# A change to a kernel

A Trainium2 kernel in raw Bass. Each change is traced through the code before it is run; then its result is given, and at the end why.

## The inputs

From the reference program:

~~~python
kernel_name = 'mk_prb_d1_jaxref_r8_5cb91b'
~~~

The reference program's inputs, by name, type and shape:

~~~text
L0_attn_x: float32 [16, 256, 128]
L0_attn_Wq: float32 [128, 128]
L0_attn_bq: float32 [128]
L0_attn_Wk: float32 [128, 128]
L0_attn_bk: float32 [128]
L0_attn_Wv: float32 [128, 128]
L0_attn_bv: float32 [128]
L0_attn_Wo: float32 [128, 128]
L0_attn_bo: float32 [128]
L0_attn_rel_k: float32 [257, 8]
L0_attn_rel_v: float32 [257, 8]
L0_ffn_W1: float32 [512, 128]
L0_ffn_b1: float32 [512]
L0_ffn_W2: float32 [128, 512]
L0_ffn_b2: float32 [128]
~~~

## The kernel

This version passes the check below. Parts that the changes do not touch are left out, as marked.

~~~python
import math
from contextlib import ExitStack
import numpy as np
import concourse.bass as bass
from concourse import mybir
F32 = mybir.dt.float32
F16 = mybir.dt.float16
BF16 = mybir.dt.bfloat16
U32 = mybir.dt.uint32
ALU = mybir.AluOpType
ACT = mybir.ActivationFunctionType
X_AXIS = mybir.AxisListType.X
B, S, D = 16, 256, 128
H = 16
HD = D // H
M = 128
NREL = 2 * M + 1
FF = 4 * D
P = 128
TOK = B * S
KH = S // P
FT = FF // P
G, HH = 4, 4
PARTS = 3
KR = PARTS * 32
QN = 32
NQB = S // QN
J, Q0 = 4, 8
BG = B // 8
UNITS = B
COLS = H * QN
CH = 4
NCH = TOK // (CH * P)
VD = HH * HD
VC = 2 * VD
RC = PARTS * HD
QH = QN // 2
LO = COLS // 2
REL_PARTS = (4,) * 8
EW = 2 * S - J
ESTART = EW - S
PAD = S - 1 - M
NU = 2 * S - P
LN_EPS = 1e-5
Q_EPS = 1e-5
SCALE = 1.0 / math.sqrt(HD)
def wait(eng, sem, value):
    if isinstance(value, int) and value <= 0:
        return
    eng.wait_ge(sem, value)
def layer_kernel(nc, x, wqT, bq, wkT, bk, wvT, bv, woT, bo, rel_kT, rel_v, w1T, b1, w2T, b2, out):
    ctx = ExitStack()
    with ctx:
        def sb(name, shape, dt):
            return ctx.enter_context(nc.sbuf_tensor(name, shape, dt))
        def sem(name):
            return ctx.enter_context(nc.semaphore(name))
        q_dram = nc.dram_tensor("q_dram", (2, D, TOK), F16, kind="Internal").ap()
        qr_dram = nc.dram_tensor("qr_dram", (2, D, TOK), F16, kind="Internal").ap()
        relv_dram = nc.dram_tensor("relv_dram", (2 * S, HD), F32, kind="Internal").ap()
        y_dram = nc.dram_tensor("y_dram", (P, TOK // P, D), F32, kind="Internal").ap()
        rel_dram = nc.dram_tensor("rel_dram", (BG * NQB, G, 2, 4, 32, P), F32, kind="Internal").ap()
# ... lines 63 to 65 left out
        hmask = sb("hmask", [P, HH], F32)
# ... lines 67 to 74 left out
        attT = sb("attT", [P, B, S], F32)
        xr = sb("xr", [P, BG, S, HD], F32)
        big = sb("big", [P, 2 * 8 * KH * COLS], F32)
        probs = big[:, :].bitcast(F16).rearrange("p (s x k b c) -> p s x k b c", s=2, x=2, b=8, k=KH)
        at = [0]
        def carve(shape, dt=F32):
            n = int(np.prod(shape)) * (2 if dt == F16 else 4) // 4
            v = big[:, at[0]:at[0] + n]
            at[0] += n
            assert at[0] <= 2 * 8 * KH * COLS
            if dt == F16:
                v = v.bitcast(F16)
            if len(shape) == 1:
                return v
            names = " ".join("abcd"[:len(shape)])
            return v.rearrange(f"p ({names}) -> p {names}", **{c: n for c, n in zip("abcd", shape)})
# ... lines 91 to 103 left out
        def in_xr(n, dt=F32):
            words = n * (2 if dt == F16 else 4) // 4
            piece = xr_flat[:, place[0]:place[0] + words]
            place[0] += words
            return piece.bitcast(F16) if dt == F16 else piece
# ... lines 109 to 137 left out
        own = sb("own", [P, 2, D], F32)
# ... lines 139 to 141 left out
        ps_s = ctx.enter_context(nc.psum_tensor("ps_s", [P, 2, KH, COLS], F32))
        ps_t = ctx.enter_context(nc.psum_tensor("ps_t", [P, 512], F32))
        ps_o = ctx.enter_context(nc.psum_tensor("ps_o", [P, 512], F32))
        ps_r = ctx.enter_context(nc.psum_tensor("ps_r", [P, 512], F32))
        ps_y = ctx.enter_context(nc.psum_tensor("ps_y", [P, 512], F32))
# ... lines 147 to 154 left out
def query_source(t, s, bg):
    return t.rearrange("s (h d) (a n c) -> s a h d n c", d=HD, a=BG, n=NQB)[1 if s == 2 else 0, bg]
def load_rel_queries(eng, v, qb, bg):
    for s in range(PARTS):
        src = query_source(v["qr_dram"], s, bg)
        for k in range(4):
            rows = slice(32 * s + HD * k, 32 * s + HD * k + HD)
            own = src.rearrange("h d n c -> d h n c")[:, :, bass.ds(qb, 1), 64 * k:64 * k + 64][:, :, 0, :]
            eng.dma_start(v["qrel"][rows, :, k, :], own).then_inc(v["qrel_in"], 16)
def load_queries(eng, v, qb, bg):
    for s in range(PARTS):
        src = query_source(v["q_dram"], s, bg)
        for k in range(4):
            rows = slice(32 * s + HD * k, 32 * s + HD * k + HD)
            own = src.rearrange("(g k) d n c -> k d g n c", k=HH)[k, :, :, bass.ds(qb, 1), :][:, :, 0, :]
            eng.dma_start(v["qbd"][rows, bg, :, k, :], own).then_inc(v["q_in"][bg], 16)
def stack_keys(eng, v, i, signal):
    cols = bass.ds(i * (2 * CH * P), 2 * CH * P)
    for g in range(G):
        for s, part in enumerate(("k_hi", "k_lo", "k_hi")):
            eng.dma_start(v["kst"][32 * s:32 * s + 32, g, cols], v[part][32 * g:32 * g + 32, cols]).then_inc(signal, 16)
def save_rest(eng, v, i, signal):
    own = bass.ds(i * (2 * CH), 2 * CH)
    eng.dma_start(v["y_dram"][:, own, :], v["x_sb"][:, own, :]).then_inc(signal, 16)
def save_natural(eng, v, i):
    bg, part = i // BG, i % BG
    for s in range(2):
        dst = v["q_dram"][s].rearrange("p (a n x c) -> a x p n c", a=BG, n=NQB, x=2)[bg, part]
        eng.dma_start(dst, v["q_nat"][i][:, s, :, :, :].rearrange("p n b q -> p n (b q)")).then_inc(v["nat_out"][i % 2], 16)
def save_queries(eng, v, bg, s):
    src = (v["q_hi"], v["q_lo"])[s]
    eng.dma_start(v["qr_dram"][s].rearrange("p (a m c) -> a p m c", a=BG, m=NQB * J)[bg],
                  src.rearrange("p (m a c) -> p m a c", a=BG, m=NQB * J)[:, :, bg, :]).then_inc(v["q_out"][bg], 16)
def down_part(nc, v, bank, fs, hid_used):
    for f in fs:
        for t in range(CH):
            for x in range(2):
                ins = nc.tensor.matmul(bank[:, P * t:P * t + P], v["hid"][:, x, f, P * t:P * t + P],
                                       v["w16"][:, 1, P * f:P * f + P], start=(f == 0 and x == 0 and t == 0),
                                       stop=False, skip_group_check=True)
        if hid_used is not None:
            ins.then_inc(hid_used, 1)
def add_bias(nc, v, bank, which):
    return nc.tensor.matmul(bank.rearrange("p (t n) -> p t n", t=CH), v["pick"][0:64, :],
                            v["bhl"][0:64, which, :].rearrange("p (o n) -> p o n", o=1).to_broadcast([64, CH, D]),
                            start=False, stop=True, skip_group_check=True)
def pair_words(v, x, q, n):
    src = v["qrel"][:, :, :, :].rearrange("p h j c -> p (h j c)").bitcast(U32).rearrange("p (m x q) -> p x q m", m=H * J, x=4)
    dst = v["by_q_room"][0:KR, :].bitcast(U32).rearrange("p (x q m) -> p x q m", x=4, q=Q0)
    return src[:, x, q:q + n, :], dst[:, x, q:q + n, :]
def half_pair(nc, v, x, half):
    src, dst = pair_words(v, x, Q0 // 2 * half, Q0 // 2)
    nc.gpsimd.tensor_copy(dst, src).then_inc(v["by_q_ready"], 1)
def build_first(nc, v):
# ... lines 209 to 219 left out
    identf, identb, negid, hmask, wv_by_d = v["identf"], v["identb"], v["negid"], v["hmask"], v["wv_by_d"]
    ps_s, ps_t, ps_o, ps_r, ps_y = v["ps_s"], v["ps_t"], v["ps_o"], v["ps_r"], v["ps_y"]
    ps_f = ps_s[:, 1, 1, :]
    E_CHUNK, GV_CHUNKS, BY_Q_CHUNK = 2, (3, 4, 5), 6
    GROUPS = ((0,), (1,), (2, 3), (4, 5), (6, 7))
    ctx = ExitStack()
    with ctx:
        def sem(name):
            return ctx.enter_context(nc.semaphore(name))
# ... lines 229 to 246 left out
        def tiles(c, n=CH):
            return slice(c * n, c * n + n)
        def third(j):
            return slice(NU // 3 * j, NU // 3 * j + NU // 3)
        def natural(t):
            return t.rearrange("p (b n q) -> p n b q", b=2, q=QN)
        def group_of(c):
            return [g for g, members in enumerate(GROUPS) if c in members][0]
# ... lines 255 to 282 left out
            def queries(i):
                sp.wait_ge(nat_hi_ready, 2 * i + 2)
                sp.wait_ge(nat_lo_ready, 2 * i + 2)
                save_natural(sp, v, i)
            def keys(i):
                sp.wait_ge(klo_ready, 2 * i + 2)
                stack_keys(sp, v, i, kst_in)
            def rest(i):
                sp.wait_ge(y_ready, 2 * i + 2)
                save_rest(sp, v, i, y_out)
# ... lines 293 to 321 left out
            def copy_xT(c):
                act.wait_ge(xnT_ready, c + 1)
                wait(act, v_ready, c - 1)
                nc.scalar.activation(xT[:, c % 2, :], ps_t[:, :], ACT.Copy).then_inc(xT_ready, 1)
                nc.scalar.activation(xT16[:, c % 2, 0, :], ps_t[:, :], ACT.Copy).then_inc(xhi_ready, 1)
            def hidden(c, f):
                act.wait_ge(h_ready, c * FT + f + 1)
                wait(act, hlo_ready[1 - f // 2], FT // 2 * (c + f // 2 - 1) + f % 2 + 1)
                nc.scalar.activation(hf[:, f % 2, :], ps_s[:, 0, f % 2, :], ACT.Relu, bias=bcol[:, 2 + f:3 + f])
                wait(act, hid_used, (c - 1) * FT + f + 1)
                nc.scalar.activation(hid[:, 0, f, :], ps_s[:, 0, f % 2, :], ACT.Relu,
                                     bias=bcol[:, 2 + f:3 + f]).then_inc(hhi_ready, 1)
            def query_high(c):
                act.wait_ge(q_ready, c + 1)
                if c == 2:
                    act.wait_ge(w1_ready, 1)
                    act.wait_ge(w2_ready, 1)
                if c == 6:
                    act.wait_ge(nat_out[1], 32)
                    act.wait_ge(qhi_ready, 4)
                    act.wait_ge(qlo_ready, 4)
                nc.scalar.activation(q_nat[c // 2][:, 0, :, 2 * (c % 2):2 * (c % 2) + 2, :], natural(ps_o[:, :]),
                                     ACT.Identity, bias=bcol[:, 0:1]).then_inc(nat_hi_ready, 1)
            def normalize(c):
                act.wait_ge(rstd_ready, group_of(c) + 1)
                wait(act, xnT_ready, c - 1)
                for t in range(CH):
                    last = nc.scalar.activation(xn[:, c % 2, t, :], x_sb[:, c * CH + t, :], ACT.Identity,
                                                bias=shift[:, c % 2, t:t + 1], scale=rstd[:, c % 2, t:t + 1])
                last.then_inc(xn_ready, 1)
# ... lines 352 to 382 left out
        def _(pool):
# ... lines 384 to 387 left out
            nc.gpsimd.affine_select(out=identf[:, :], in_=identf[:, :], compare_op=ALU.not_equal, fill=1.0, base=0,
                                    pattern=[[-1, P]], channel_multiplier=1).then_inc(ident_ready, 1)
            pool.wait_ge(ones_ready, 2)
            def inverse_deviation(g):
                members = GROUPS[g]
                pool.wait_ge(var_ready, g + 1)
                own = slice(members[0] % 2, members[0] % 2 + len(members))
                nc.gpsimd.tensor_tensor(rstd[:, own, :].rearrange("p a t -> p (a t)"),
                                        vare[:, own, :].rearrange("p a t -> p (a t)"),
                                        neghalf[:, 0:CH * len(members)], ALU.pow).then_inc(power_ready, 1)
                pool.wait_ge(power_ready, g + 1)
                nc.gpsimd.tensor_tensor(shift[:, own, :].rearrange("p a t -> p (a t)"),
                                        mv[:, own, :, :].rearrange("p a t n -> p (a t) n")[:, :, 0],
                                        rstd[:, own, :].rearrange("p a t -> p (a t)"), ALU.mult).then_inc(rstd_ready, 1)
            def residues(part, s, c):
                pool.wait_ge((nat_hi_ready, nat_lo_ready)[s], c + 1)
                own = part.rearrange("p (n j x q y) -> p n j x q y", n=NQB, j=J, x=B // 2, y=2)[:, :, :, c, :, :]
                for b in range(2):
                    ins = nc.gpsimd.tensor_copy(own[:, :, :, :, b],
                                                q_nat[c // 2][:, s, :, 2 * (c % 2) + b, :].rearrange("p n (q j) -> p n j q", j=J))
                return ins
            def hidden_low(c, f):
                pool.wait_ge(hhi_ready, c * FT + f + 1)
                nc.gpsimd.tensor_tensor(hid[:, 1, f, :], hf[:, f % 2, :], hid[:, 0, f, :], ALU.subtract).then_inc(hlo_ready[0], 1)
            nc.gpsimd.memset(v["qbd"][:, :, :, :, :].rearrange("p s g h c -> p (s g h c)").bitcast(F32), 0.0).then_inc(zero_q, 1)
# ... lines 413 to 415 left out
            for c in range(NCH):
# ... lines 417 to 425 left out
                if c == E_CHUNK:
                    pool.wait_ge(qlo_ready, c + 1)
                    pool.wait_ge(e_hi_ready, 1)
                    nc.gpsimd.tensor_tensor(e4[32:64, :], eraw[32:64, :], e4[32:64, :], ALU.subtract).then_inc(v["e_ready"], 1)
                    pool.wait_ge(v["e_ready"], 1)
                if c in GV_CHUNKS:
                    j = GV_CHUNKS.index(c)
                    pool.wait_ge(gv_hi_ready, j + 1)
                    nc.gpsimd.tensor_tensor(gv[:, third(j), 2 * HD:RC], gvraw[:, third(j), :], gv[:, third(j), 0:HD], ALU.subtract)
                if c == BY_Q_CHUNK:
                    pool.wait_ge(v["qrel_in"], 16 * PARTS * 4)
                    pool.wait_ge(nat_out[0], 32)
                    for part in range(2):
                        half_pair(nc, v, 0, part)
        @block.vector
        def _(dve):
            done = [0]
            def step(ins):
                done[0] = done[0] + 1
                ins.then_inc(dve_step, 1)
                dve.wait_ge(dve_step, done[0])
            def sums(c):
                for t in range(CH):
                    last = nc.vector.bn_stats(stats[:, c % 2, t, :], x_sb[:, c * CH + t, :])
                return last
            def variance(g, last):
                step(last)
                own = slice(GROUPS[g][0] % 2, GROUPS[g][0] % 2 + len(GROUPS[g]))
                st, m = (t[:, own, :, :].rearrange("p a t n -> p (a t) n") for t in (stats, mv))
                nc.vector.tensor_tensor(m[:, :, 0], st[:, :, 1], st[:, :, 4], ALU.add)
                nc.vector.tensor_tensor(m[:, :, 1], st[:, :, 1], st[:, :, 4], ALU.subtract)
                step(nc.vector.tensor_tensor(m[:, :, 2], st[:, :, 2], st[:, :, 5], ALU.add))
                nc.vector.tensor_scalar(m[:, :, 0], m[:, :, 0], -0.5, None, ALU.mult)
                nc.vector.tensor_scalar(m[:, :, 2], m[:, :, 2], 1.0 / D, LN_EPS, ALU.mult, ALU.add)
                step(nc.vector.tensor_tensor(m[:, :, 1], m[:, :, 1], m[:, :, 1], ALU.mult))
                nc.vector.scalar_tensor_tensor(out=vare[:, own, :].rearrange("p a t -> p (a t)"), in0=m[:, :, 1], scalar=0.25,
                                               in1=m[:, :, 2], op0=ALU.mult, op1=ALU.add).then_inc(var_ready, 1)
            def low_input(c):
                dve.wait_ge(xhi_ready, c + 1)
                nc.vector.tensor_tensor(xT16[:, c % 2, 1, :], ps_t[:, :], xT16[:, c % 2, 0, :], ALU.subtract).then_inc(xlo_ready, 1)
            def query_low(c):
                dve.wait_ge(nat_hi_ready, c + 1)
                for b in range(2):
                    hi, lo = (q_nat[c // 2][:, s, :, 2 * (c % 2) + b, :] for s in range(2))
                    ins = nc.vector.scalar_tensor_tensor(
                        out=lo, in0=ps_o[:, S * b:S * b + S].rearrange("p (n q) -> p n q", q=QN),
                        scalar=bcol[:, 0:1], in1=hi, op0=ALU.add, op1=ALU.subtract)
                ins.then_inc(nat_lo_ready, 1)
            def add_hidden(c):
                dve.wait_ge(f_ready, c + 1)
                nc.vector.tensor_tensor(x_sb[:, tiles(c), :], ps_f.rearrange("p (t n) -> p t n", t=CH),
                                        x_sb[:, tiles(c), :], ALU.add).then_inc(y_ready, 1)
            def hidden_low(c, f):
                dve.wait_ge(hhi_ready, c * FT + f + 1)
                nc.vector.tensor_tensor(hid[:, 1, f, :], hf[:, f % 2, :], hid[:, 0, f, :],
                                        ALU.subtract).then_inc(hlo_ready[1], 1)
            def key_low(c):
                dve.wait_ge(khi_ready, c + 1)
                nc.vector.scalar_tensor_tensor(
                    out=k_lo[:, tiles(c, CH * P)], in0=ps_r[:, :], scalar=bcol[:, 1:2],
                    in1=k_hi[:, tiles(c, CH * P)], op0=ALU.add, op1=ALU.subtract).then_inc(klo_ready, 1)
            def values(c):
                dve.wait_ge(v_ready, c + 1)
                v4 = ps_y[:, :].rearrange("p (t g e) -> p t g e", t=CH, g=G)
                v_hi = v_sb[:, tiles(c), :, 0:VD]
                nc.vector.tensor_copy(v_hi, v4).then_inc(v_copied, 1)
                dve.wait_ge(v_copied, 2 * c + 1)
                nc.vector.tensor_tensor(v_sb[:, tiles(c), :, VD:VC], v4, v_hi, ALU.subtract).then_inc(v_copied, 1)
# ... lines 494 to 511 left out
            def ternary(w, signal):
                step(nc.vector.tensor_scalar(wneg[:, w, :], w1_sb[:, w, :], wthr[:, 2 + w:3 + w], None, ALU.is_lt))
                nc.vector.scalar_tensor_tensor(out=w16[:, w, :], in0=w1_sb[:, w, :], scalar=wthr[:, w:w + 1],
                                               in1=wneg[:, w, :], op0=ALU.is_gt, op1=ALU.subtract).then_inc(signal, 1)
# ... lines 516 to 530 left out
            def next_sums(c):
                if c == 0:
                    dve.wait_ge(x_in[2], 16)
                    sums(2)
                if c == 1:
                    dve.wait_ge(x_in[3], 16)
                if c + 3 < NCH:
                    last = sums(c + 3)
                    if c % 2 == 0:
                        variance(group_of(c + 3), last)
            for c in range(NCH):
# ... lines 542 to 554 left out
                if c == 0:
                    ternary(1, w2_ready)
                    dve.wait_ge(pad_in, 32)
                    mid = PAD + M
                    nc.vector.tensor_copy(eraw[:, 0:mid], rcol[:, 0:1].to_broadcast([KR, mid])).then_inc(pads_ready, 1)
                    nc.vector.tensor_copy(eraw[:, mid:], rcol[:, 1:2].to_broadcast([KR, EW - mid])).then_inc(pads_ready, 1)
        @block.tensor
        def _(pe):
            def transpose(c):
                pe.wait_ge(xn_ready, c + 1)
                wait(pe, xlo_ready, c)
                for t in range(CH):
                    ins = nc.tensor.transpose(ps_t[:, P * t:P * t + P], xn[:, c % 2, t, :], identf[:, :])
                ins.then_inc(xnT_ready, 1)
            def up(c, f):
                wait(pe, hhi_ready, c * FT + f - 1)
                for x in range(2):
                    ins = nc.tensor.matmul(ps_s[:, 0, f % 2, :], w16[:, 0, P * f:P * f + P], xT16[:, c % 2, x, :],
                                           start=(x == 0), stop=(x == 1))
                ins.then_inc(h_ready, 1)
            def down(c, f):
                if f == 0:
                    wait(pe, y_ready, c)
                pe.wait_ge(hlo_ready[f // 2], FT // 2 * c + f % 2 + 1)
                down_part(nc, v, ps_f, (f,), hid_used)
            pe.wait_ge(ones_ready, 2)
            pe.wait_ge(wabs_ready, 1)
            nc.tensor.matmul(ps_f[:, 0:2], onesf, wabs[:, :], start=True, stop=True).then_inc(gamma_ready, 1)
            pe.wait_ge(ident_ready, 1)
            transpose(0)
            pe.wait_ge(w_in, 48)
            for c in range(NCH):
                pe.wait_ge(xT_ready, c + 1)
                wait(pe, nat_lo_ready, c)
                nc.tensor.matmul(ps_o[:, :], wqkv[:, 0, :], xT[:, c % 2, :], start=True, stop=True).then_inc(q_ready, 1)
                if c == 0:
                    pe.wait_ge(w1_ready, 1)
# ... lines 592 to 605 left out
                up(c, 3)
                wait(pe, klo_ready, c)
                nc.tensor.matmul(ps_r[:, :], wqkv[:, 1, :], xT[:, c % 2, :], start=True, stop=True).then_inc(k_ready, 1)
                if c < NCH - 1:
                    transpose(c + 1)
                wait(pe, v_copied, 2 * c)
                if c == 0:
                    pe.wait_ge(wv_ready, 1)
# ... lines 614 to 618 left out
def build_main(nc, v):
    q_out, nat_out = v["q_out"], v["nat_out"]
    kst, e4, qbd, qrel, qrel_by_q, v_sb, gv, probs = v["kst"], v["e4"], v["qbd"], v["qrel"], v["qrel_by_q"], v["v_sb"], v["gv"], v["probs"]
    s0, p32, rT, land, rrden, wo_sb = v["s0"], v["p32"], v["rT"], v["land"], v["rrden"], v["wo_sb"]
    attT, mx, mcol, rel_dram = v["attT"], v["mx"], v["mcol"], v["rel_dram"]
    own, hmask = v["own"], v["hmask"]
    identb, negid = v["identb"], v["negid"]
    ps_s, ps_o, ps_r, ps_y = v["ps_s"], v["ps_o"], v["ps_r"], v["ps_y"]
    ps_tb = v["ps_t"][:, 0:COLS // 2].bitcast(BF16).rearrange("p (g n) -> p g n", g=G)
    PIECE = 8 * QN // 4
    NDMA = PARTS * 4
    LOADS = G
    HALVES = (((2, 1), (3, 0)), ((3, 1),), (), (), ((0, 0),), ((0, 1),), ((1, 0), (1, 1)), ((2, 0),))
    y_dram, out, ps_t = v["y_dram"], v["out"], v["ps_t"]
    OUT_PARTS = [(bg, qh) for qh in range(KH) for bg in range(BG)]
    NT = TOK // P
# ... lines 635 to 638 left out
    ALL = NQB * UNITS
    ctx = ExitStack()
    with ctx:
        def sem(name):
            return ctx.enter_context(nc.semaphore(name))
# ... lines 644 to 657 left out
        exp_ready, pv_ready, own_ready, out_summed = sem("exp_ready"), sem("pv_ready"), sem("own_ready"), sem("out_summed")
# ... lines 659 to 662 left out
        def loop(eng, body):
            for qb in range(NQB):
                body(qb, qb == NQB - 1)
        def relative_of(qb, k, first):
            if qb == NQB - 1 and k in (first - 2, first):
                return qb, 0, (k - first + 2) // 2
            for bg in range(BG):
                for half in range(2):
                    at = first + 8 * bg + 4 * half
                    own = qb - at // UNITS
                    if k == at % UNITS and own >= 0 and (own, bg) != (NQB - 1, 0):
                        return own, bg, half
        def stage_at(qb, k, steps):
            for m in range(BG * NQB - 3):
                if UNITS * qb + k - 8 * m == steps[m < BG * NQB - 4]:
                    return m
        def load_last(eng, half, groups):
            m = BG * NQB - 1
            eng.wait_ge(rel_out[half], 16 * (m + 1))
            for g in groups:
                src = rel_dram[m, g, half].rearrange("j (y d) (h n) -> (d h) j y n", d=HD, h=HH)
                eng.dma_start(land[32 * g:32 * g + 32, m % 2, 4 * half:4 * half + 4, :, :], src).then_inc(last_in[half], 16)
        def block_of_att(m):
            qb, bg = m // BG, m % BG
            return attT[:, 8 * bg:8 * bg + 8, QN * qb:QN * qb + QN].rearrange("p b (x s) -> p x b s", x=8)
        def landed(m, part):
            return land[:, m % 2, :, part, :].rearrange("p x (s b) -> p x b s", b=8)
        def reciprocals(m):
            return rrden[:, m % 2, :].rearrange("p (x s b) -> p x b s", x=8, b=8)
        def unit(qb, k):
            if k < 0 and isinstance(qb, int) and qb == 0:
                return None
            return (qb - 1, k + UNITS) if k < 0 else (qb, k)
        @block.gpsimd
        def _(pool):
            def low_part(qb, k):
                pool.wait_ge(hi_ready, UNITS * qb + k + 1)
                nc.gpsimd.tensor_tensor(probs[:, k // 8, 1, 1, k % 8, :], p32[:, k % 2, 1, :],
                                        probs[:, k // 8, 0, 1, k % 8, :], ALU.subtract).then_inc(lo1_ready, 1)
            def add_high(m):
                pool.wait_ge(out_summed, 8 * (m + 1))
                pool.wait_ge(land_in[m % 2], 16 * LOADS * (m // 2 + 1))
                nc.gpsimd.tensor_tensor(block_of_att(m), block_of_att(m), landed(m, 0), ALU.add).then_inc(att_hi_added, 1)
            def add_low(m):
                pool.wait_ge(att_hi_added, m + 1)
                nc.gpsimd.tensor_tensor(block_of_att(m), block_of_att(m), landed(m, 2), ALU.add).then_inc(att_lo_added, 1)
            def normalize(m):
                pool.wait_ge(att_lo_added, m + 1)
                pool.wait_ge(rrden_ready, 4 * (m + 1))
                nc.gpsimd.tensor_tensor(block_of_att(m), block_of_att(m),
                                        reciprocals(m), ALU.mult).then_inc(att_ready, 1)
            def body(qb, last):
                for k in range(UNITS):
                    n = UNITS * qb + k
                    su = qb * BG + k // 8 + (k % 8 >= 4)
                    for x, half in HALVES[k % 8] if 0 < su < NQB * BG else ():
                        pool.wait_ge(qrel_in, (su + 1) * (16 * NDMA))
                        pool.wait_ge(scores_ready, 8 * (su - 1) + 2 * x + 2)
                        pool.wait_ge(maxT_ready, n + 1)
                        half_pair(nc, v, x, half)
                    if unit(qb, k - 1):
                        if n + 1 < ALL:
                            pool.wait_ge(half_copied, n + 2)
                            pool.wait_ge(scores_ready, n + 2)
                        low_part(*unit(qb, k - 1))
                    for steps, stage in (((25, 25), add_high), ((27, 27), add_low), ((29, 33), normalize)):
# ... lines 729 to 740 left out
        def _(sp):
            save_natural(sp, v, NCH // 2 - 1)
            def load_out_weights(g):
                for h in range(HH):
                    sp.dma_start(wo_sb[32 * g + h:32 * g + 32:HH, :], v["woT"][32 * g + HD * h:32 * g + HD * h + HD, :]).then_inc(wo_in, 16)
            def save_relative(m, half):
                sp.wait_ge(rel_moved, 2 * m + half + 1)
                sp.dma_start(rel_dram[m, :, half].rearrange("g j c n -> (j c) g n"),
                             rT[:, half, :].rearrange("p (g n) -> p g n", g=G)).then_inc(rel_out[half], 16)
            def load_relative(m):
                for half in range(2):
                    sp.wait_ge(rel_out[half], 16 * (m + 1))
                if m > 1:
                    sp.wait_ge(att_ready, m - 1)
                for g in range(G):
                    src = rel_dram[m, g].rearrange("i j (y d) (h n) -> (d h) (i j) y n", d=HD, h=HH)
                    sp.dma_start(land[32 * g:32 * g + 32, m % 2, :, :, :], src).then_inc(land_in[m % 2], 16)
            def body(qb, last):
                for bg in range(BG):
# ... lines 760 to 768 left out
                    if su == 1:
                        sp.wait_ge(rest_added, 1)
                        save_rest(sp, v, NCH // 2 - 1, v["y_last"])
                    wait(sp, scores_ready, 8 * (su - 1))
                    if su == 1:
                        sp.wait_ge(nat_out[0], 64)
# ... lines 775 to 785 left out
            def load_rest(m):
                bg, qh = OUT_PARTS[m]
                sp.dma_start(y_v[:, qh, 8 * bg:8 * bg + 8, :], y_src[:, qh, 8 * bg:8 * bg + 8, :]).then_inc(y_in[m], 16)
            def save_out(m, half):
                bg, qh = OUT_PARTS[m]
                b0 = 8 * bg + 4 * half
                sp.wait_ge(y_sum_ready, 2 * m + half + 1)
                sp.dma_start(out_t[qh, :, b0:b0 + 4, :], y_v[:, qh, b0:b0 + 4, :]).then_inc(y_sum_out, 16)
# ... lines 794 to 813 left out
        def _(pe):
            def scores(qb, k):
# ... lines 816 to 821 left out
                for kh in range(KH):
                    wait(pe, (exp0_ready, exp_ready)[kh], UNITS * qb + k - 1)
                    bank = ps_s[:, k % 2, kh, :]
                    for g in range(G):
# ... lines 826 to 828 left out
                    for q in range(Q0):
                        rhs = qrel_by_q[:, k % 8 // 2, q, :, k % 2]
                        first = ESTART - QN * qb + P * kh - J * q
                        ins = nc.tensor.matmul(bank.rearrange("p (h q j) -> p h q j", q=Q0, j=J)[:, :, q, :], e4[:, first:first + P],
                                               rhs.rearrange("p (h j) -> p h j", j=J),
                                               start=False, stop=(q == Q0 - 1), skip_group_check=True)
                    ins.then_inc((half_ready, scores_ready)[kh], 1)
            def pv(qb, k):
                n = UNITS * qb + k
                pe.wait_ge(hi_ready, n + 1)
                pe.wait_ge(lo0_ready, n + 1)
                pe.wait_ge(lo1_ready, n + 1)
                wait(pe, own_ready, n)
                for kh in range(KH):
                    for x, low in ((0, 0), (1, 0), (0, 1)):
                        for g in range(G):
                            val = v_sb[:, KH * k + kh, g, VD * low:VD * low + VD]
                            ins = nc.tensor.matmul(ps_o[32 * g:32 * g + 32, 0:P], val, probs[:, k // 8, x, kh, k % 8, P * g:P * g + P],
                                                   start=(kh == 0 and x == 0 and low == 0), stop=(kh == KH - 1 and low == 1),
                                                   skip_group_check=True)
                ins.then_inc(pv_ready, 1)
            def relative(qb, bg, part):
                first, last = sum(REL_PARTS[:part]), sum(REL_PARTS[:part + 1])
                if first % QH == 0:
                    wait(pe, rel_moved, 2 * (BG * qb + bg) + first // QH)
                if first == 0 and qb == 0 and bg == 0:
                    pe.wait_ge(rel_zero, 1)
                if first == 0:
                    pe.wait_ge(lo0_ready, UNITS * qb + 8 * bg + 8)
                    pe.wait_ge(lo1_ready, UNITS * qb + 8 * bg + 8)
# ... lines 859 to 869 left out
                if last % QH == 0:
                    ins.then_inc(rel_ready, 1)
            def relative_step(qb, k):
                if qb == NQB - 1 and 9 <= k < 13:
                    relative(qb, 0, 2 * (k - 9))
                    relative(qb, 0, 2 * (k - 9) + 1)
                for bg in range(BG):
                    for back in range(2):
                        part = k + UNITS * back - (9 + 8 * bg)
                        if qb - back == NQB - 1:
                            continue
                        if 0 <= part < len(REL_PARTS) and not (back and isinstance(qb, int) and qb == 0):
                            relative(qb - back, bg, part)
            def project(m):
                bg, qh = OUT_PARTS[m]
                if m == 0:
                    pe.wait_ge(wo_in, 16 * H)
                    pe.wait_ge(exp_ready, ALL - 1)
                pe.wait_ge(att_ready, (BG * NQB // KH, BG * NQB - 2)[qh])
                if m == 1:
                    pe.wait_ge(exp_ready, ALL)
                if m == 2:
                    pe.wait_ge(mcol_ready, ALL)
                    pe.wait_ge(own_ready, ALL)
                wait(pe, last_ready, (0, 2 + 2 * bg)[qh])
                for half in range(2):
                    wait(pe, y_sum_ready, 2 * (m - 3) + half + 1 if m == 3 else 0)
                    for b in range(4):
                        b0 = 8 * bg + 4 * half + b
                        ins = nc.tensor.matmul(banks[m][half][:, P * b:P * b + P], attT[:, b0, P * qh:P * qh + P], wo_sb,
                                               start=True, stop=True)
                    ins.then_inc(out_ready, 1)
            def body(qb, last):
                for k in range(UNITS):
                    n = UNITS * qb + k
                    pe.wait_ge(max_ready, n + 1)
                    wait(pe, mcol_ready, n)
                    for g in range(G):
                        ins = nc.tensor.transpose(ps_tb[:, g, :], mx[:, P * g:P * g + P], identb[:, :])
                    ins.then_inc(maxT_ready, 1)
                    if k < UNITS - 1:
                        scores(qb, k + 1)
# ... lines 912 to 917 left out
                    for kh in range(KH):
                        for g in range(G):
                            ins = nc.tensor.matmul(ps_s[:, k % 2, kh, P * g:P * g + P],
                                                   mcol[:, k % 2, g:g + 1].to_broadcast([P, P]), negid[:, :],
                                                   start=False, stop=(g == G - 1), skip_group_check=True)
                        ins.then_inc((shifted0, shifted)[kh], 1)
                    if unit(qb, k - 2):
                        pv(*unit(qb, k - 2))
# ... lines 926 to 940 left out
        def _(act):
            def copy_half(qb, k):
                n = UNITS * qb + k
                act.wait_ge(half_ready, n + 1)
                wait(act, max_ready, n)
                nc.scalar.activation(s0[:, :], ps_s[:, k % 2, 0, :], ACT.Copy).then_inc(half_copied, 1)
            def move_relative(qb, bg, half):
                done = 2 * (BG * qb + bg) + half + 1
                act.wait_ge(rel_ready, done)
                wait(act, rel_out[half], 16 * (BG * qb + bg))
                nc.scalar.activation(rT[:, half, :].rearrange("p (h s b) -> p h s b", h=H, b=8),
                                     ps_r[:, :].rearrange("p (s b h) -> p h s b", s=4, h=H), ACT.Copy).then_inc(rel_moved, 1)
            def exponentials(qb, k):
                n = UNITS * qb + k
                act.wait_ge(shifted0, n + 1)
                wait(act, lo0_ready, n)
                heads_last(ps_y[:, :], k, 0).then_inc(exp0_ready, 1)
                act.wait_ge(shifted, n + 1)
                wait(act, lo1_ready, n - 1)
                heads_last(p32[:, k % 2, 1, :], k, 1).then_inc(exp_ready, 1)
            def heads_last(dst, k, kh):
                return nc.scalar.activation(dst.rearrange("p (g q h) -> p g q h", g=G, h=HH),
                                            ps_s[:, k % 2, kh, :].rearrange("p (g h q) -> p g q h", g=G, h=HH), ACT.Exp, scale=SCALE)
            def high_part(qb, k, kh):
                n = UNITS * qb + k
                if kh == 0:
                    act.wait_ge(exp0_ready, n + 1)
                    if k % 8 == 0:
                        wait(act, rel_ready, 2 * (BG * qb + k // 8 - 1))
                    if qb == 0 and k == 0:
                        act.wait_ge(v["y_out"], 16 * (NCH // 2 - 1))
                    if qb == 0 and k == 4:
                        act.wait_ge(v["y_last"], 16)
                    if qb == 0 and k == 8:
                        act.wait_ge(q_out[1], 32)
                        act.wait_ge(v["kst_last"], 16 * PARTS * G)
                else:
                    act.wait_ge(exp_ready, n + 1)
                nc.scalar.activation(probs[:, k // 8, 0, kh, k % 8, :], (ps_y[:, :], p32[:, k % 2, 1, :])[kh],
                                     ACT.Copy).then_inc((hi0_ready, hi_ready)[kh], 1)
            def body(qb, last):
                for k in range(UNITS):
                    if unit(qb, k - 1):
                        exponentials(*unit(qb, k - 1))
                    rel = relative_of(qb, k, 13)
                    if rel:
                        move_relative(*rel)
                    if unit(qb, k - 1):
                        high_part(*unit(qb, k - 1), 0)
                    if k < UNITS - 1:
                        copy_half(qb, k + 1)
                    elif not last:
                        copy_half(qb + 1, 0)
                    if unit(qb, k - 1):
                        high_part(*unit(qb, k - 1), 1)
            act.wait_ge(nat_out[0], 64)
            copy_half(0, 0)
            loop(act, body)
            exponentials(NQB - 1, UNITS - 1)
            high_part(NQB - 1, UNITS - 1, 0)
            high_part(NQB - 1, UNITS - 1, 1)
            move_relative(NQB - 1, 1, 0)
            move_relative(NQB - 1, 1, 1)
            act.wait_ge(att_ready, BG * NQB - 2)
            for half in range(2):
                load_last(act, half, range(2, 4))
        @block.vector
        def _(dve):
            def maximum(qb, k):
                n = UNITS * qb + k
                dve.wait_ge(half_copied, n + 1)
                dve.wait_ge(scores_ready, n + 1)
                nc.vector.tensor_tensor(mx[:, :], s0[:, :], ps_s[:, k % 2, 1, :], ALU.max).then_inc(max_ready, 1)
            def low_part(qb, k):
                dve.wait_ge(hi0_ready, UNITS * qb + k + 1)
                nc.vector.tensor_tensor(probs[:, k // 8, 1, 0, k % 8, :], ps_y[:, :],
                                        probs[:, k // 8, 0, 0, k % 8, :], ALU.subtract).then_inc(lo0_ready, 1)
            def own_heads(qb, k):
                n = UNITS * qb + k
                dve.wait_ge(pv_ready, n + 1)
                wait(dve, out_summed, n - 1)
                nc.vector.tensor_tensor(own[:, k % 2, :].rearrange("p (q h) -> p q h", h=HH), ps_o[:, 0:P].rearrange("p (q h) -> p q h", h=HH),
                                        hmask[:, :].rearrange("p (o h) -> p o h", o=1).to_broadcast([P, QN, HH]),
                                        ALU.mult).then_inc(own_ready, 1)
            def sum_heads(qb, k):
                dve.wait_ge(own_ready, UNITS * qb + k + 1)
                if qb == 0 and k == 12:
                    dve.wait_ge(nat_out[1], 64)
                nc.vector.tensor_reduce(attT[:, k, QN * qb:QN * qb + QN], own[:, k % 2, :].rearrange("p (q h) -> p q h", h=HH),
                                        X_AXIS, ALU.add).then_inc(out_summed, 1)
            def denominators(m, piece):
                if m == BG * NQB - 1:
                    dve.wait_ge(last_in[piece // 2], 16 * G)
                elif piece == 0:
                    dve.wait_ge(land_in[m % 2], 16 * LOADS * (m // 2 + 1))
                if piece == 0:
                    wait(dve, att_ready, m - 1)
                part = slice(PIECE * piece, PIECE * piece + PIECE)
                nc.vector.reciprocal(rrden[:, m % 2, part].rearrange("p (x n) -> p x n", x=2),
                                     land[:, m % 2, 2 * piece:2 * piece + 2, 1, :]).then_inc(rrden_ready, 1)
            def body(qb, last):
                for k in range(UNITS):
                    n = UNITS * qb + k
                    dve.wait_ge(maxT_ready, n + 1)
                    wait(dve, shifted, n - 1)
                    nc.vector.tensor_reduce(mcol[:, k % 2, :], ps_tb, X_AXIS, ALU.max).then_inc(mcol_ready, 1)
                    if qb == 0 and k == 1:
                        dve.wait_ge(rest_ready, 1)
                        own = bass.ds(TOK // P - CH, CH)
                        nc.vector.tensor_tensor(v["x_sb"][:, own, :], ps_r[:, :].rearrange("p (t n) -> p t n", t=CH),
                                                v["x_sb"][:, own, :], ALU.add).then_inc(rest_added, 1)
                        dve.wait_ge(rest_added, 1)
                        nc.vector.memset(ps_r[:, :], 0.0).then_inc(rel_zero, 1)
                    if unit(qb, k - 3):
                        own_heads(*unit(qb, k - 3))
                    if unit(qb, k - 1):
                        low_part(*unit(qb, k - 1))
                    if k < UNITS - 1:
                        maximum(qb, k + 1)
                    elif not last:
                        maximum(qb + 1, 0)
                    for piece in range(4):
                        m = stage_at(qb, k, (25 + piece, 26 + 2 * piece))
                        if m is not None:
                            denominators(m, piece)
                    if unit(qb, k - 3):
                        sum_heads(*unit(qb, k - 3))
            maximum(0, 0)
            loop(dve, body)
            def finish_half(m, half):
                done = 2 * (m - (BG * NQB - BG)) + half + 1
                x = slice(4 * half, 4 * half + 4)
                sums = block_of_att(m)[:, x]
                for piece in range(2):
                    denominators(m, 2 * half + piece)
                dve.wait_ge(out_summed, 8 * (m + 1))
                nc.vector.tensor_tensor(sums, sums, landed(m, 0)[:, x], ALU.add).then_inc(last_hi_added, 1)
                dve.wait_ge(last_hi_added, done)
                nc.vector.tensor_tensor(sums, sums, landed(m, 2)[:, x], ALU.add).then_inc(last_lo_added, 1)
                dve.wait_ge(last_lo_added, done)
                dve.wait_ge(rrden_ready, 4 * m + 2 * half + 2)
                nc.vector.tensor_tensor(sums, sums, reciprocals(m)[:, x], ALU.mult).then_inc(last_ready, 1)
            def add_rest(m):
                bg, qh = OUT_PARTS[m]
                dve.wait_ge(y_in[m], 16)
                for half in range(2):
                    dve.wait_ge(out_ready, 2 * m + half + 1)
                    b0 = 8 * bg + 4 * half
                    nc.vector.tensor_tensor(y_v[:, qh, b0:b0 + 4, :], banks[m][half].rearrange("p (b n) -> p b n", b=4),
                                            y_v[:, qh, b0:b0 + 4, :], ALU.add).then_inc(y_sum_ready, 1)
            own_heads(NQB - 1, UNITS - 3)
            sum_heads(NQB - 1, UNITS - 3)
            low_part(NQB - 1, UNITS - 1)
            own_heads(NQB - 1, UNITS - 2)
            sum_heads(NQB - 1, UNITS - 2)
            for piece in range(4):
                denominators(BG * NQB - 3, piece)
            own_heads(NQB - 1, UNITS - 1)
            sum_heads(NQB - 1, UNITS - 1)
            add_rest(0)
            for half in range(2):
                finish_half(BG * NQB - 2, half)
            add_rest(1)
            finish_half(BG * NQB - 1, 0)
            add_rest(2)
            finish_half(BG * NQB - 1, 1)
            add_rest(3)
def kernel(**inputs):
    import concourse.bacc as bacc
    from concourse.bass_utils import run_bass_kernel_spmd
    names = {"L0_attn_x": "x", "L0_attn_Wq": "wqT", "L0_attn_bq": "bq", "L0_attn_Wk": "wkT", "L0_attn_bk": "bk",
# ... lines 1112 to 1116 left out
    for name, short in names.items():
# ... lines 1118 to 1120 left out
        args[short] = nc.dram_tensor(f"in_{short}", a.shape, mybir.dt.from_np(a.dtype), kind="ExternalInput").ap()
    out = nc.dram_tensor("out", (B, S, D), F32, kind="ExternalOutput").ap()
# ... lines 1123 to 1126 left out
~~~

## The check

Each version is built for the chip and then run in the instruction-level simulator with its race detector on. The run must end, and the outputs must be finite and agree with the reference within bounds. A version can fail by a data race, a semaphore race, a deadlock, NaN or inf, wrong values, a read of memory that it has not written, or a refusal by the build. The simulator fills memory that was never written with NaN and refuses most reads of bytes that still belong to an earlier tile.

## Change 1, to the kernel above

~~~diff
--- before.py
+++ after.py
@@ -700,7 +700,7 @@
                 nc.gpsimd.tensor_tensor(probs[:, k // 8, 1, 1, k % 8, :], p32[:, k % 2, 1, :],
                                         probs[:, k // 8, 0, 1, k % 8, :], ALU.subtract).then_inc(lo1_ready, 1)
             def add_high(m):
-                pool.wait_ge(out_summed, 8 * (m + 1))
+                pool.wait_ge(out_summed, 4 * (m + 1))
                 pool.wait_ge(land_in[m % 2], 16 * LOADS * (m // 2 + 1))
                 nc.gpsimd.tensor_tensor(block_of_att(m), block_of_att(m), landed(m, 0), ALU.add).then_inc(att_hi_added, 1)
             def add_low(m):
@@ -838,12 +838,13 @@
                 pe.wait_ge(hi_ready, n + 1)
                 pe.wait_ge(lo0_ready, n + 1)
                 pe.wait_ge(lo1_ready, n + 1)
-                wait(pe, own_ready, n)
+                wait(pe, own_ready, n // 2)
+                room = slice(P * (n % 2), P * (n % 2) + P)
                 for kh in range(KH):
                     for x, low in ((0, 0), (1, 0), (0, 1)):
                         for g in range(G):
                             val = v_sb[:, KH * k + kh, g, VD * low:VD * low + VD]
-                            ins = nc.tensor.matmul(ps_o[32 * g:32 * g + 32, 0:P], val, probs[:, k // 8, x, kh, k % 8, P * g:P * g + P],
+                            ins = nc.tensor.matmul(ps_o[32 * g:32 * g + 32, room], val, probs[:, k // 8, x, kh, k % 8, P * g:P * g + P],
                                                    start=(kh == 0 and x == 0 and low == 0), stop=(kh == KH - 1 and low == 1),
                                                    skip_group_check=True)
                 ins.then_inc(pv_ready, 1)
@@ -890,7 +891,7 @@
                     pe.wait_ge(exp_ready, ALL)
                 if m == 2:
                     pe.wait_ge(mcol_ready, ALL)
-                    pe.wait_ge(own_ready, ALL)
+                    pe.wait_ge(own_ready, ALL // 2)
                 wait(pe, last_ready, (0, 2 + 2 * bg)[qh])
                 for half in range(2):
                     wait(pe, y_sum_ready, 2 * (m - 3) + half + 1 if m == 3 else 0)
@@ -982,15 +983,15 @@
                 for k in range(UNITS):
                     if unit(qb, k - 1):
                         exponentials(*unit(qb, k - 1))
-                    rel = relative_of(qb, k, 13)
-                    if rel:
-                        move_relative(*rel)
                     if unit(qb, k - 1):
                         high_part(*unit(qb, k - 1), 0)
                     if k < UNITS - 1:
                         copy_half(qb, k + 1)
                     elif not last:
                         copy_half(qb + 1, 0)
+                    rel = relative_of(qb, k, 13)
+                    if rel:
+                        move_relative(*rel)
                     if unit(qb, k - 1):
                         high_part(*unit(qb, k - 1), 1)
             act.wait_ge(nat_out[0], 64)
@@ -1015,18 +1016,20 @@
                 dve.wait_ge(hi0_ready, UNITS * qb + k + 1)
                 nc.vector.tensor_tensor(probs[:, k // 8, 1, 0, k % 8, :], ps_y[:, :],
                                         probs[:, k // 8, 0, 0, k % 8, :], ALU.subtract).then_inc(lo0_ready, 1)
-            def own_heads(qb, k):
-                n = UNITS * qb + k
-                dve.wait_ge(pv_ready, n + 1)
-                wait(dve, out_summed, n - 1)
-                nc.vector.tensor_tensor(own[:, k % 2, :].rearrange("p (q h) -> p q h", h=HH), ps_o[:, 0:P].rearrange("p (q h) -> p q h", h=HH),
-                                        hmask[:, :].rearrange("p (o h) -> p o h", o=1).to_broadcast([P, QN, HH]),
+            def own_pair(qb, k):
+                pair = (UNITS * qb + k) // 2
+                dve.wait_ge(pv_ready, 2 * pair + 2)
+                wait(dve, out_summed, pair)
+                nc.vector.tensor_tensor(own[:, :, :].rearrange("p s (q h) -> p (s q) h", h=HH),
+                                        ps_o[:, 0:2 * P].rearrange("p (q h) -> p q h", h=HH),
+                                        hmask[:, :].rearrange("p (o h) -> p o h", o=1).to_broadcast([P, 2 * QN, HH]),
                                         ALU.mult).then_inc(own_ready, 1)
-            def sum_heads(qb, k):
-                dve.wait_ge(own_ready, UNITS * qb + k + 1)
-                if qb == 0 and k == 12:
+            def sum_pair(qb, k):
+                dve.wait_ge(own_ready, (UNITS * qb + k) // 2 + 1)
+                if qb == 0 and k == 13:
                     dve.wait_ge(nat_out[1], 64)
-                nc.vector.tensor_reduce(attT[:, k, QN * qb:QN * qb + QN], own[:, k % 2, :].rearrange("p (q h) -> p q h", h=HH),
+                nc.vector.tensor_reduce(attT[:, k - 1:k + 1, QN * qb:QN * qb + QN],
+                                        own[:, :, :].rearrange("p s (q h) -> p s q h", h=HH),
                                         X_AXIS, ALU.add).then_inc(out_summed, 1)
             def denominators(m, piece):
                 if m == BG * NQB - 1:
@@ -1051,8 +1054,6 @@
                                                 v["x_sb"][:, own, :], ALU.add).then_inc(rest_added, 1)
                         dve.wait_ge(rest_added, 1)
                         nc.vector.memset(ps_r[:, :], 0.0).then_inc(rel_zero, 1)
-                    if unit(qb, k - 3):
-                        own_heads(*unit(qb, k - 3))
                     if unit(qb, k - 1):
                         low_part(*unit(qb, k - 1))
                     if k < UNITS - 1:
@@ -1063,8 +1064,9 @@
                         m = stage_at(qb, k, (25 + piece, 26 + 2 * piece))
                         if m is not None:
                             denominators(m, piece)
-                    if unit(qb, k - 3):
-                        sum_heads(*unit(qb, k - 3))
+                    if k % 2 and unit(qb, k - 2):
+                        own_pair(*unit(qb, k - 2))
+                        sum_pair(*unit(qb, k - 2))
             maximum(0, 0)
             loop(dve, body)
             def finish_half(m, half):
@@ -1073,7 +1075,7 @@
                 sums = block_of_att(m)[:, x]
                 for piece in range(2):
                     denominators(m, 2 * half + piece)
-                dve.wait_ge(out_summed, 8 * (m + 1))
+                dve.wait_ge(out_summed, 4 * (m + 1))
                 nc.vector.tensor_tensor(sums, sums, landed(m, 0)[:, x], ALU.add).then_inc(last_hi_added, 1)
                 dve.wait_ge(last_hi_added, done)
                 nc.vector.tensor_tensor(sums, sums, landed(m, 2)[:, x], ALU.add).then_inc(last_lo_added, 1)
@@ -1088,15 +1090,11 @@
                     b0 = 8 * bg + 4 * half
                     nc.vector.tensor_tensor(y_v[:, qh, b0:b0 + 4, :], banks[m][half].rearrange("p (b n) -> p b n", b=4),
                                             y_v[:, qh, b0:b0 + 4, :], ALU.add).then_inc(y_sum_ready, 1)
-            own_heads(NQB - 1, UNITS - 3)
-            sum_heads(NQB - 1, UNITS - 3)
             low_part(NQB - 1, UNITS - 1)
-            own_heads(NQB - 1, UNITS - 2)
-            sum_heads(NQB - 1, UNITS - 2)
             for piece in range(4):
                 denominators(BG * NQB - 3, piece)
-            own_heads(NQB - 1, UNITS - 1)
-            sum_heads(NQB - 1, UNITS - 1)
+            own_pair(NQB - 1, UNITS - 1)
+            sum_pair(NQB - 1, UNITS - 1)
             add_rest(0)
             for half in range(2):
                 finish_half(BG * NQB - 2, half)
~~~

### Trace

1. The hunks in order.
- Pool `add_high`: the threshold on `out_summed` goes from `8 * (m + 1)` to `4 * (m + 1)`.
- PE `pv`: waits for `own_ready` at `n // 2`, and writes `ps_o` columns `room`, 0:128 or 128:256 by parity.
- `project` at m == 2: `own_ready` goes from ALL to `ALL // 2`.
- ACT body: `move_relative` goes after `copy_half` and before `high_part(..., 1)`. It touches `ps_r`, `rT`, `rel_ready`, `rel_moved` and `rel_out`.
- DVE: `own_pair` and `sum_pair` replace the per-unit helpers, on 256 columns of `ps_o`, all of `own`, and two rows of `attT`.
- DVE body: the helpers run at odd k for unit k - 2, at the end of the step.
- `finish_half`: `out_summed` at `4 * (m + 1)`.
- DVE tail: one pair, after `low_part` and the denominators.

2. Which pairs are formed? At qb 0, k = 1, `unit(0, -1)` is None. At k = 3 the unit is 1, so `pair = 0` and the wait is `pv_ready` 2. At k = 15 the unit is 13, pair 6, `pv_ready` 14. At qb 1, k = 1 the unit is (0, 15), pair 7, `pv_ready` 16. At qb 7, k = 15 the unit is n = 125, pair 62. The tail has n = 127, pair 63, `pv_ready` 128. All 64 pairs occur once, in order, and `k - 1:k + 1` always starts on an even row.

3. Can PE overwrite a room that DVE still reads? `pv(2p)` and `pv(2p+1)` both wait for `own_ready` p, which pair p - 1 brings when its multiply completes. With n = 2, 3 the threshold is 1; with n = 126, 127 it is 63. DVE reads pair p only after `pv_ready` 2p + 2, which sits on the last matmul of `pv(2p+1)`, and the Trainium skill's TensorE page says matmuls complete in program order. PE and DVE are therefore never in the `ps_o` bank together. That orders the bank, and not only the columns.

4. Does the second unit's start flag damage the first unit's sum? Both rooms share one bank. `start` is true for each g at kh 0, x 0, low 0, and each g is its own 32-partition quadrant. The Trainium skill's PSUM page says the flag clears the bits over bank and quadrant but leaves the data. `pv(2p)` has issued all its accumulations before `pv(2p+1)` starts, so no later matmul accumulates into room 0 before the read. Within one unit, later matmuls carry no start and accumulate on their own columns. The stored values survive.

5. Shapes and operands. `own` is [P, 2, 128]; "p s (q h) -> p (s q) h" gives [P, 64, 4], as does `ps_o[:, 0:256]`, and the mask broadcasts to [P, 64, 4]. The reduce reads [P, 2, 32, 4] over h and writes [P, 2, 32] in `attT`. One multiply input is in PSUM and one in SBUF, which the Vector engine may take. The matmul output is 128 fp32 columns inside one bank, on the same partitions as before. No buffer grows.

6. Is `own` safe on DVE itself? `own_pair` waits for `out_summed` at `pair`, so the earlier reduce is complete: pair 1 waits for 1, pair 63 for 63. `sum_pair` waits for `own_ready` pair + 1, so it sees the finished multiply. Both same-engine hazards carry a semaphore, and each semaphore has a single incrementing engine.

7. Early storage of `attT`. The old code waited for `nat_out[1]` 64 at unit 12. The new one waits when k == 13, and that pair writes rows 12 and 13, so the wait precedes both. Lower rows are written later than before, never earlier.

8. Consumers of `out_summed`. Block m holds units 8m to 8m + 7, four pairs. `add_high(0)` needs 4, which means units 0 to 7; `add_high(12)` needs 52, which means unit 103. `finish_half` needs 60 for m = 14 and 64 for m = 15, and the total reached is 64. `project(2)` needs `own_ready` 64, again the total. No threshold is short or unreachable.

9. Can the later pair deadlock PE and DVE? PE step 4 runs `pv(2)`, needing `own_ready` 1. DVE gives it at the end of step 3, after `pv_ready` 2 from `pv(1)` in PE step 3. `pv(1)` needs DVE `low_part(1)` from step 2, and Pool `low_part(1)`, whose waits include `half_copied` 4 and `scores_ready` 4. Those are unit 3, made by ACT and PE in their step 2. PE step 3 also needs `mcol_ready` from the start of DVE step 3. Nothing in it needs the pair at the end of that step. At the last steps, `pv(126)` and `pv(127)` need 63, which DVE brings at k = 15 before its tail. Then `low_part(7, 15)` precedes the last pair, as `pv(127)` requires.

10. Denominators now stand before the pair. Piece 0 for m < 12 is at n = 8m + 26 and waits for `land_in` and `att_ready` m - 1. `normalize(m - 2)` sits at Pool step 8m + 17, and its fourth `rrden` piece at DVE step 8m + 16. The landing needs `rel_moved` from ACT step 8m + 17. For m = 12 the pieces are at 121 to 124 and `normalize` is at 125. In the tail, m = 13 needs `att_ready` 12, whose `normalize(11)` is at 121. None of these needs the postponed pair of the same step.

11. Does the ACT reorder form a cycle? Half 0 of block (qb, 0) is completed by part 3 at PE k = 12 and moved at ACT k = 13. The move now follows `copy_half(14)`, which needs scores of unit 14. Those scores are in PE step 13, and part 4 there waits for `rel_moved`. The printed body issues `scores(qb, k + 1)` directly after the transposes; the line calling `relative_step` is left out. At move step 17, which is step 1 of the next qb, `high_part(0, 0)` wants `rel_ready` for both halves of block (qb, 0), finished by part 7 in PE step 0, before that move is needed. At step 9, `high_part(8, 0)` wants the block whose part 7 fell in step 8. In the last qb the moves at 11 and 13 follow parts 3 at k = 10 and 7 at k = 12. No cycle shows, given scores before `relative_step`.

12. Does another access rely on the old ACT order? `move_relative` keeps its waits on `rel_ready` and `rel_out`, and PE refills `ps_r` only after `rel_moved`. `copy_half` keeps `max_ready`, and `high_part(..., 1)` keeps `exp_ready`. The delay of `hi_ready` by one copy is awaited by `pv` through the same count. Parts of `relative` and the PE body are left out, so their unseen waits are not judged.

13. Weighing. The counts halve consistently in all five consumers. The riskiest new access is the 256-column read of `ps_o` with the next pair's writes behind it; `wait(pe, own_ready, n // 2)` and `dve.wait_ge(pv_ready, 2 * pair + 2)` close it. What remains is the unseen place of `relative_step`. The forecast is a pass.

Verdict before the run: it passes the check (chance of passing: 88 in 100).

### Result

The version passed the check. It also gave the right result on a Trainium2 chip.

## Why change 1 passed

A near version failed with a data race:

~~~text
PsumBankConflict: PSUM bank conflict (core 0): PE WRITE(ps_o) and the earlier DVE READ(ps_o) both use PSUM bank 5, partitions 0-31, and nothing orders them: the earlier instruction is DVE instruction #723 and engine PE is only synchronized with DVE instructions through #722.
Prior Instruction I-17398 : DVE TensorTensor wait:S[out_summed]>=62 out=[dt.float32@own_set:[[256, 128], [1, 256]]] in=[dt.float32@ps_o_set:[[512, 128], [1, 256]], dt.float32@hmask_set:[[4, 128], [0, 64], [1, 4]]] op=AluOpType.mult  update:S[own_ready]++1
[cut]
~~~

From that version to this one:

~~~diff
--- before.py
+++ after.py
@@ -839,6 +839,6 @@
                 pe.wait_ge(lo0_ready, n + 1)
                 pe.wait_ge(lo1_ready, n + 1)
-                wait(pe, own_ready, (n - 4) // 2 + 1)
-                room = slice(P * (n % 4), P * (n % 4) + P)
+                wait(pe, own_ready, n // 2)
+                room = slice(P * (n % 2), P * (n % 2) + P)
                 for kh in range(KH):
                     for x, low in ((0, 0), (1, 0), (0, 1)):
@@ -1021,7 +1021,6 @@
                 dve.wait_ge(pv_ready, 2 * pair + 2)
                 wait(dve, out_summed, pair)
-                at = 2 * P * (pair % 2)
                 nc.vector.tensor_tensor(own[:, :, :].rearrange("p s (q h) -> p (s q) h", h=HH),
-                                        ps_o[:, at:at + 2 * P].rearrange("p (q h) -> p q h", h=HH),
+                                        ps_o[:, 0:2 * P].rearrange("p (q h) -> p q h", h=HH),
                                         hmask[:, :].rearrange("p (o h) -> p o h", o=1).to_broadcast([P, 2 * QN, HH]),
                                         ALU.mult).then_inc(own_ready, 1)
~~~

The change could most easily have broken at `ps_o`. One DVE multiply now reads columns 0:256, two units at once, while PE has the next pair to write in the same bank.

`wait(pe, own_ready, n // 2)` keeps them apart. Both units of pair p wait for p increments, so the multiply of pair p - 1 has completed. In return, `dve.wait_ge(pv_ready, 2 * pair + 2)` holds the read until both units are written.

The near version waited for `(n - 4) // 2 + 1`, which is `n // 2 - 1`, and alternated between two column ranges. Its message shows the DVE multiply with `wait:S[out_summed]>=62`, which is pair 62, reading 256 columns from the start of `ps_o`. For n = 126 and 127, that version's wait asks for only 62 increments, reached by pair 61. This fits "only synchronized with DVE instructions through #722" against the read #723. The PE write is likely from n = 126, at columns 256 and up, since n = 127 also waits for `lo0_ready` 128, which DVE raises only after #723; the message does not name it.

Disjoint columns do not help. The Trainium skill's PSUM page makes bank and quadrant the unit of collision, and the message likewise names bank 5, partitions 0-31. In this version n = 126 waits for 63, so #723 would be covered.

The trace in hindsight. Step 3 decided it, including "That orders the bank, and not only the columns".

Step 7 is false in "Lower rows are written later than before, never earlier": an even row keeps its step, and an odd row below the tail comes one step earlier. Row 1 moves from k = 4 to k = 3. The wait at k == 13 still precedes rows 12 and 13.

Step 12 is false in "The delay of `hi_ready` by one copy": `high_part(..., 1)` followed `move_relative` and `copy_half` before the change too, so `hi_ready` has the same work ahead of it, and only `hi0_ready` and `half_copied` come earlier.

Step 13 is false in "all five consumers": six waits use the new counts, three on `out_summed` and three on `own_ready`.

Step 11 assumed that scores precede `relative_step`, on left-out lines; step 9's need for the current `mcol_ready` also rests on a left-out wait. The pass settles the doubt about a cycle in the simulator, and the chip run also ended with the right result.

To carry over. When one read of a PSUM bank is widened to cover several units, check that the writer's wait for the next group covers that read's completion for the whole bank and quadrant, even if the new columns are disjoint.
